# A change to a kernel

A Trainium2 kernel in raw Bass. Each change is traced through the code before it is run; then its result is given, and at the end why.

## The inputs

From the reference program:

~~~python
kernel_name = 'mk_decoder_preln_d2_seqx_r8_7d42bb'
~~~

The reference program's inputs, by name, type and shape:

~~~text
x: float32 [2, 512, 128]
ctx_1024: float32 [2, 77, 128]
L0_attn_Wq: float32 [128, 128]
L0_attn_bq: float32 [128]
L0_attn_Wk: float32 [128, 128]
L0_attn_bk: float32 [128]
L0_attn_Wv: float32 [128, 128]
L0_attn_bv: float32 [128]
L0_attn_Wo: float32 [128, 128]
L0_attn_bo: float32 [128]
L0_attn_sample_idx: int32 [256]
L0_xattn_Wq: float32 [128, 128]
L0_xattn_bq: float32 [128]
L0_xattn_Wk: float32 [128, 128]
L0_xattn_bk: float32 [128]
L0_xattn_Wv: float32 [128, 128]
L0_xattn_bv: float32 [128]
L0_xattn_Wo: float32 [128, 128]
L0_xattn_bo: float32 [128]
L0_ffn_router_weight: float32 [16, 128]
L0_ffn_e_bias: float32 [16]
L0_ffn_gate_w: float32 [16, 64, 128]
L0_ffn_up_w: float32 [16, 64, 128]
L0_ffn_down_w: float32 [16, 128, 64]
L0_ffn_sh_gate_w: float32 [128, 128]
L0_ffn_sh_up_w: float32 [128, 128]
L0_ffn_sh_down_w: float32 [128, 128]
L1_attn_w_r: float32 [128, 128]
L1_attn_w_k: float32 [128, 128]
L1_attn_w_v: float32 [128, 128]
L1_attn_w_g: float32 [128, 128]
L1_attn_w_o: float32 [128, 128]
L1_attn_time_maa_k: float32 [128]
L1_attn_time_maa_v: float32 [128]
L1_attn_time_maa_r: float32 [128]
L1_attn_time_maa_g: float32 [128]
L1_attn_time_decay: float32 [16]
L1_attn_time_faaaa: float32 [16]
L1_attn_ln_g: float32 [128]
L1_attn_ln_b: float32 [128]
L1_xattn_W_q: float32 [128, 128]
L1_xattn_b_q: float32 [128]
L1_xattn_W_k: float32 [128, 128]
L1_xattn_b_k: float32 [128]
L1_xattn_W_v: float32 [128, 128]
L1_xattn_b_v: float32 [128]
L1_xattn_W_o: float32 [128, 128]
L1_xattn_b_o: float32 [128]
L1_ffn_router_w: float32 [4, 128]
L1_ffn_rn_g: float32 [128]
L1_ffn_rn_b: float32 [128]
L1_ffn_w1: float32 [4, 128, 256]
L1_ffn_ln_g: float32 [4, 256]
L1_ffn_ln_b: float32 [4, 256]
L1_ffn_w2: float32 [4, 256, 128]
L1_ffn_on_g: float32 [128]
L1_ffn_on_b: float32 [128]
~~~

## The kernel

This version passes the check below. Parts that the changes do not touch are left out, as marked.

~~~python
from contextlib import ExitStack
import concourse.bass as bass
from concourse import mybir
ALU = mybir.AluOpType
ACT = mybir.ActivationFunctionType
AXX = mybir.AxisListType.X
F32 = mybir.dt.float32
BF16 = mybir.dt.bfloat16
F32R = mybir.dt.float32r
I32 = mybir.dt.int32
U32 = mybir.dt.uint32
P = 128
D = 128
B, S = 2, 512
T = B * S
NT = T // P
CB = S // P
H, HD = 16, 8
# ... lines 19 to 21 left out
G = H // 4
NC = 77
NCP = NC + 1
HK = H * NC
NB = -(-HK // P)
VW = D + H
CW = 103
KP = 3 * CW
E, EG = 16, 4
# ... lines 31 to 39 stand in the diff
        "td", "rn_g", "rn_b", "hn_g", "hn_b"]
COL = {n: i for i, n in enumerate(COLS)}
NCOL = len(COLS) + 16
ROWS = ["a_bv", "a_bo", "x0_bv", "x0_bo", "x1_bv", "x1_bo", "on_g", "on_b"]
# ... lines 44 to 47 left out
def build(nc, x, sidx, consts, small, selx, bdx, cols, rows, wa, wb, ctxt, wm, rw, wr, tdrow, urow, w1, w2, rwf, ebias, out):
    with ExitStack() as ctx:
        def sb(name, shape, dt=F32):
            return ctx.enter_context(nc.sbuf_tensor(name, shape, dt))
        made = {}
        def s(name):
            if name not in made:
                made[name] = ctx.enter_context(nc.semaphore(name))
            return made[name]
        ps = ctx.enter_context(nc.psum_tensor("ps", [P, 8, 512], F32))
        cst = sb("cst", [P, 6 * P + 512])
        ident, ones, inv_s = cst[:, 0:P], cst[:, P:2 * P], cst[:, 2 * P:3 * P]
# ... lines 60 to 73 left out
        wm_sb = sb("wm_sb", [P, 3 * NM * P])
# ... lines 75 to 77 left out
        rw_sb = sb("rw_sb", [P, E + FE])
# ... lines 79 to 88 left out
        def w(n):
            for names, t in ((WA, wa_sb), (WB, wb_sb), (WR, wr_sb)):
                if n in names:
                    i = names.index(n)
                    return t[:, i * P:(i + 1) * P]
        x_tm = sb("x_tm", [P, NT, D])
        xn_tm = sb("xn_tm", [P, NT, D])
        xnT = sb("xnT", [P, B, S + 1])
        KT = sb("KT", [P, B, S])
        V_tm = sb("V_tm", [P, NT, D])
        attnT = sb("attnT", [P, B, S])
        big = sb("big", [P, 8192])
        sel_sb = KT[:, 0, :].bitcast(BF16)
        QT = big[:, 7168:8192].rearrange("p (b n) -> p b n", b=B)
        aux = sb("aux", [P, 4096])
# ... lines 104 to 113 left out
        Qp_f, Qp = sb2("Qp", [P, G, T])
        bd_f, bd = sb2("bd", [P, 4096])
# ... lines 116 to 136 left out
        def xnchunk(c):
            return xnT[:, c // CB, 1 + (c % CB) * P:1 + (c % CB + 1) * P]
# ... lines 139 to 173 left out
        dgt = attnT[:, 1, 0:256].rearrange("p (n d) -> p n d", n=8)
        dg = attnT[:, 1, 256:512].rearrange("p (n d) -> p n d", n=8)
        QTx = Qh_f
        NPT = 12
        PTx = [aux[:, i * S:(i + 1) * S] for i in range(8)] + [big[:, 4096 + i * S:4096 + (i + 1) * S] for i in range(4)]
        rsx = big[:, 6144:6656]
        NAT_BANK = ((0, 2, 6, 0, 2, 6, 0, 2), (6, 4, 6, 4, 6, 4, 6, 4))
        MAX_BANK = (4, 7)
        MASK_PARTS = ((0, 0, 0, 103, 0), (1, 0, 103, 128, 0), (1, 25, 0, 78, 1), (2, 0, 78, 128, 1), (2, 50, 0, 53, 2))
        V_BANK, SUM_BANK, OUT_BANK = (4, 6), (5, 7), (5, 4)
        sg = sb("sg", [P, NT, E])
        sc = sb("sc", [P, NT, E])
        rt = aux[:, 2048:2560].rearrange("p (c n) -> p c n", c=NT)
        masked = sb("masked", [P, NT, E + 4])
        struck = sb("struck", [P, NT, E + 4])
# ... lines 189 to 199 stand in the diff
        KTr = Ql_f
        Pr = big[:, 4096:8192].rearrange("p (i h t) -> p i h t", i=2, h=H)
        Rw = aux[:, 0:1024].rearrange("p (b n) -> p b n", b=B)
        Ktm = aux[:, 1024:2048].rearrange("p (c n) -> p c n", c=NT)
        GT = aux[:, 2048:3072].rearrange("p (b n) -> p b n", b=B)
        Vx = big[:, 0:4096].rearrange("p (i h n) -> p i h n", i=2, h=H)
        gv = sb("gv", [P, B, CB * H])
        gn = sb("gn", [P, B, CB * H])
        gy = sb("gy", [P, B, CB * H])
        gx = [attnT[:, 0, :], KT[:, 0, :]]
        yc = aux[:, 3072:4096].rearrange("p (b n) -> p b n", b=B)
# ... lines 211 to 213 left out
        sq = xn_tm[:, :, :].rearrange("p (b c) d -> p b (c d)", b=B)
        hn = [t.rearrange("p (c n) -> p c n", n=FE * FH) for t in
              (big[:, 0:4096], Wtab[:, :, :].rearrange("p h n -> p (h n)"),
               Qp_f[:, :, :].rearrange("p g t -> p (g t)")[:, 0:2 * FE * FH])]
# ... lines 218 to 231 left out
        def _(sp):
            for b in range(B):
                sp.dma_start(x_tm[:, b * CB:(b + 1) * CB, :], x_v[:, b * CB:(b + 1) * CB, :]).then_inc(s(f"x_in{b}"), 16)
                if b == 0:
                    sp.dma_start(cst[:, :], consts).then_inc(s("in_first"), 16)
                    sp.dma_start(sidx_i, sidx).then_inc(s("in_first"), 16)
                    sp.dma_start(sm[:, :], small).then_inc(s("in_first"), 16)
            sp.dma_start(wa_sb[:, :], wa).then_inc(s("in_attn"), 16)
            sp.dma_start(colsb[:, :], cols).then_inc(s("in_attn"), 16)
            sp.dma_start(rowsb[:, :], rows).then_inc(s("in_attn"), 16)
            sp.dma_start(ctxT[:, :, :], ctxt).then_inc(s("in_ctx"), 16)
            sp.dma_start(wb_sb[:, :], wb).then_inc(s("in_ctx"), 16)
            for c, r0, p0, p1, n in MASK_PARTS:
                sp.dma_start(headsum[r0:r0 + p1 - p0, c, :], bdx[p0:p1, n, 0:32]).then_inc(s("in_ctx"), 16)
            sp.dma_start(tdr[:, :], tdrow).then_inc(s("in_ctx"), 16)
            sp.dma_start(ur[:, :], urow).then_inc(s("in_ctx"), 16)
            sp.dma_start(rw_sb[:, 0:E], rw).then_inc(s("in_moe"), 16)
            sp.dma_start(eb_sb[:, :], ebias).then_inc(s("in_moe"), 16)
            sp.dma_start(wm_sb[:, :], wm).then_inc(s("in_moe"), 16)
            sp.dma_start(wr_sb[:, :], wr).then_inc(s("in_last"), 16)
# ... lines 252 to 258 stand in the diff
                sp.wait_ge(s("final"), b + 1)
                sp.dma_start(out_v[:, b * CB:(b + 1) * CB, :], otm[:, b * CB:(b + 1) * CB, :]).then_inc(s("stored"), 16)
            sp.wait_ge(s("stored"), 16 * B)
        def wait_x(eng, k, c):
            if k == 0:
                eng.wait_ge(s(f"x_in{c // CB}"), 16)
            else:
                eng.wait_ge(s("x_up"), NT * (k - 1) + c + 1)
        @block.tensor
        def _(pe):
            mm, tr = nc.tensor.matmul, nc.tensor.transpose
# ... lines 270 to 275 stand in the diff
                        pe.wait_ge(s(sem), NT * k + CB * b + j + 1)
                        i = tr(ps[:, bank + b, j * P:(j + 1) * P], xn_tm[:, CB * b + j, :], ident)
                    i.then_inc(s(out_sem), 1)
            pe.wait_ge(s("filled"), 1)
            keep_warm(24, 0)
            pe.wait_ge(s("in_first"), 16 * 3)
            ln_transpose(0)
            pe.wait_ge(s("ohs"), 1)
            for b in range(B):
                for c in range(CB):
                    i = mm(ps[:, b, 0:NS], xn_tm[:, CB * b + c, :], ohs[:, c, :], start=(c == 0), stop=(c == CB - 1))
# ... lines 287 to 291 left out
            for b in range(B):
                pe.wait_ge(s("xnT"), b + 1)
                mm(ps[:, 4 + b, :], w("a_q"), xnT[:, b, 1:S + 1], start=True, stop=True).then_inc(s("a_q_ps"), 1)
            for b in range(B):
                mm(ps[:, b, :], w("a_k"), xnT[:, b, 1:S + 1], start=True, stop=True).then_inc(s("a_k_ps"), 1)
# ... lines 297 to 441 left out
            def context(l, k):
                L = f"x{l}"
# ... lines 444 to 446 left out
                for b in range(B):
                    pe.wait_ge(s("xnT"), 2 * k + b + 1)
                    mm(ps[:, 4 + b, :], w(f"{L}_q"), xnT[:, b, 1:S + 1], start=True, stop=True).then_inc(s("x_q_ps"), 1)
# ... lines 450 to 452 left out
                def natural(b, r):
                    j, u = r // 2, r % 2
                    bank, done = NAT_BANK[b][r], 16 * l + 8 * b
# ... lines 456 to 466 left out
                    for v in range(2):
                        rows = slice(32 * (2 * u + v), 32 * (2 * u + v) + 32)
# ... lines 469 to 475 left out
                def scores(b, c, g):
                    n, rows, cols = 12 * b + 4 * c + g, slice(32 * g, 32 * g + 32), slice(c * CW, (c + 1) * CW)
# ... lines 478 to 483 left out
                    mm(ps[0:CW, g, :], Kbd[rows, l, b, cols], QTx[rows, b, :], start=True, stop=False)
                    mm(ps[0:CW, g, :], indT[rows, cols], mneg[rows, b, :], start=False, stop=True).then_inc(s("x_st_ps"), 1)
                def values(b, c):
# ... lines 487 to 494 left out
                        mm(ps[32 * g:32 * g + 32, SUM_BANK[b], :], headsum[0:CW, c, :], PTx[n % NPT][0:CW, :], start=(c == 0),
                           stop=(c == 2)).then_inc(s("x_sum"), 1)
                    for g in range(G):
# ... lines 498 to 510 stand in the diff
                        max_transpose(0, (r - 3) // 2)
                max_transpose(0, 3)
                for g in range(G):
# ... lines 514 to 525 left out
                for c in range(3):
                    for g in range(G):
                        scores(1, c, g)
                    if c < 2:
# ... lines 530 to 596 stand in the diff
            keep_warm(3, 4)
            pe.wait_ge(s("in_last"), 16 * 2)
            def r_project_r(b):
# ... lines 600 to 609 left out
            def r_project_rows(b):
# ... lines 611 to 613 left out
                else:
                    pe.wait_ge(s("xnT"), 8)
# ... lines 616 to 631 left out
            def r_scores(c):
# ... lines 633 to 635 left out
                for q in range(4):
                    rows = slice(32 * q, 32 * q + 32)
                    if c >= 1:
                        pe.wait_ge(s("r_p"), 4 * (c - 1) + q + 1)
                    mm(ps[:, q, :], KTr[rows, b, ts], Rbd[rows, b, :, ts], start=True, stop=True).then_inc(s("r_s_ps"), 1)
# ... lines 641 to 670 left out
            def r_spread(b):
                pe.wait_ge(s("r_rs"), b + 1)
                for j in range(CB):
                    i = mm(ps[:, 6 + b, j * P:(j + 1) * P], gx[b][:, j * P:(j + 1) * P],
                           ident, start=True, stop=True)
# ... lines 676 to 704 left out
            r_spread(0)
            r_mean(1)
            r_variance(1)
# ... lines 708 to 714 stand in the diff
            keep_warm(3, 0)
            pe.wait_ge(s("in_late"), 16 * 2)
            pe.wait_ge(s("xnT"), 12)
            def f_hidden(c):
# ... lines 719 to 721 left out
                for v in range(2):
                    i = mm(ps[:, HB[c % 3] + v, :], xnchunk(c), w1_sb[:, v * 512:(v + 1) * 512], start=True, stop=True)
# ... lines 724 to 750 left out
            ln_transpose(0, sem="hn2", out_sem="hnT_ps", bank=4)
# ... lines 752 to 754 left out
            for c in range(NT):
                i = mm(ps[:, 5, c * FE:(c + 1) * FE], hnT[:, c // CB, (c % CB) * P:(c % CB + 1) * P],
                       rw_sb[:, E:E + FE], start=True, stop=True)
# ... lines 758 to 766 left out
            f_down(0)
            f_turn(1, range(8))
            f_down(1)
# ... lines 770 to 775 stand in the diff
                        act.wait_ge(s("filled"), 2)
                    act.wait_ge(s("xnT_ps"), 2 * k + b + 1)
                    A(xnT[:, b, 1:S + 1], ps[:, 6 + b, :], ACT.Copy).then_inc(s("xnT"), 1)
            ln_copy(0)
            for b in range(B):
                act.wait_ge(s("xsamp_ps"), b + 1)
                A(xsamp[:, b, :], ps[:, b, 0:NS], ACT.Copy).then_inc(s("xsamp"), 1)
            act.wait_ge(s("in_attn"), 16 * 3)
            for b in range(B):
                act.wait_ge(s("ks_ps"), b + 1)
                A(KsT[:, b, :], ps[:, 2 + b, 0:NS], ACT.Identity, bias=col("a_bk")).then_inc(s("ks"), 1)
            for b in range(B):
                act.wait_ge(s("ks"), b + 1)
                A(Ksh[:, b, :], KsT[:, b, :], ACT.Copy).then_inc(s("ksh"), 1)
            for b in range(B):
                act.wait_ge(s("a_q_ps"), b + 1)
                A(QT[:, b, :], ps[:, 4 + b, :], ACT.Identity, bias=col("a_bq")).then_inc(s("a_q"), 1)
                act.wait_ge(s("a_q"), b + 1)
                A(Qh[:, b, :], QT[:, b, :], ACT.Copy).then_inc(s("a_qh"), 1)
# ... lines 795 to 804 left out
            def query_rows(m):
                act.wait_ge(s("a_pk_ps"), m + 1)
                A(Qp[:, m % G, (m // G) * S:(m // G + 1) * S], ps[:, 6, :], ACT.Copy).then_inc(s("a_qp"), 1)
            key_blocks(0)
            query_rows(0)
            for b in range(B):
                act.wait_ge(s("a_k_ps"), b + 1)
                A(KT[:, b, :], ps[:, b, :], ACT.Identity, bias=col("a_bk")).then_inc(s("a_k"), 1)
            def pre_copies():
                for i, (l, kind) in enumerate(PRE_ORDER):
                    act.wait_ge(s("pre_ps"), i + 1)
                    if kind == "k":
                        act.wait_ge(s("bkm"), 2)
                        src = ps[:, 6, 0:B * NCP].rearrange("p (b n) -> p b n", b=B)[:, :, 0:NC]
# ... lines 819 to 825 left out
            for n in range(B * G * CB):
# ... lines 827 to 833 left out
                elif n in QROWS_AT:
                    b = QROWS_AT.index(n)
                    act.wait_ge(s("a_qt_ps"), b + 1)
                    A(Qh[:, b, :], ps[:, 6, :], ACT.Copy).then_inc(s("a_qth"), 1)
                if n == 5:
                    act.wait_ge(s("in_ctx"), 16 * 9)
                    A(lamr[:, :], tdr[:, :], ACT.Exp).then_inc(s("lam"), 1)
                    A(lamc[:, 0:1], col("td"), ACT.Exp).then_inc(s("lam"), 1)
                if n == 13:
                    act.wait_ge(s("lam_ok"), 4)
                    A(rpow[:, :], trow, ACT.Exp, scale=lamc[:, 1:2]).then_inc(s("tabs"), 1)
                    A(kpow[:, :], lamr[:, :], ACT.Exp, scale=ncol).then_inc(s("tabs"), 1)
                    A(w128, lamc[:, 1:2], ACT.Exp, scale=float(P)).then_inc(s("tabs"), 1)
                if n == 21:
                    act.wait_ge(s("gap"), 1)
                    A(Wtab[:, :, :], Wtab[:, :, :], ACT.Exp, scale=-1.0).then_inc(s("wexp"), 1)
            act.wait_ge(s("mT_ps"), 1)
            A(MT[:, 0, :], ps[0:32, 6, :], ACT.Copy).then_inc(s("mT"), 1)
            act.wait_ge(s("vm_ps"), B)
            A(Vmb[:, :, :].rearrange("p b d -> p (b d)"), ps[:, 2, 0:2 * P], ACT.Copy).then_inc(s("vm"), 1)
            A(Vmc[:, :], ps[:, 2, 256:256 + B], ACT.Copy).then_inc(s("vm"), 1)
            for n in range(B * G + 1):
                if n < B * G:
# ... lines 857 to 859 left out
                    A(Pa[:, n % 2, :], ps[:, n % 2, :], ACT.Exp, bias=nb[:, n:n + 1], scale=ASCALE,
                      accum_out=rsum[:, n:n + 1]).then_inc(s("a_exp"), 1)
                m = n - 1
                if m >= 0:
# ... lines 864 to 866 left out
                    A(PTa[:, m % 2, :], ps[:, 2 + m % 2, :], ACT.Copy).then_inc(s("pta"), 1)
            for b in range(B):
                act.wait_ge(s("ao_ps"), b + 1)
                A(attnT[:, b, :], ps[:, 6 + b, :], ACT.Identity, bias=Vmc[:, b:b + 1]).then_inc(s("a_at"), 1)
            def context(l, k):
                L = f"x{l}"
                ln_copy(k)
                for b in range(B):
                    act.wait_ge(s("x_q_ps"), 2 * l + b + 1)
                    A(QTx[:, b, :], ps[:, 4 + b, :], ACT.Identity, bias=col(f"{L}_bq")).then_inc(s("x_qt"), 1)
# ... lines 877 to 882 stand in the diff
                    if n >= NPT:
                        act.wait_ge(s("x_sum"), 24 * l + n - NPT + 1)
                        act.wait_ge(s("x_pv"), 24 * l + n - NPT + 1)
                    A(PTx[n % NPT][0:CW, :], ps[0:CW, n % 4, :], ACT.Exp, scale=ASCALE).then_inc(s("x_exp"), 1)
# ... lines 887 to 901 stand in the diff
                ts = slice(h * 256, (h + 1) * 256)
                act.wait_ge(s("r_pj_ps"), 4 * b + 1)
                for j in range(4):
                    i = A(Rbd[:, b, j, ts], ps[:, 4, ts], ACT.Copy, scale=gm[:, j:j + 1])
                i.then_inc(s("rbd"), 1)
            def r_keys(b):
                act.wait_ge(s("r_pj_ps"), 4 * b + 2)
                A(KTr[:, b, :], ps[:, (5, 7)[b], :], ACT.Copy).then_inc(s("r_kt"), 1)
            def r_values(b):
                act.wait_ge(s("r_pj_ps"), 4 * b + 4)
                A(V_tm[:, CB * b:CB * b + CB, :], ps[:, (6, 7)[b], :].rearrange("p (c d) -> p c d", c=CB),
                  ACT.Copy).then_inc(s("r_vt"), 1)
            def r_gates(b):
                act.wait_ge(s("r_gp_ps"), b + 1)
                A(GT[:, b, :], ps[:, 4, :], ACT.Silu).then_inc(s("r_g"), 1)
            def r_sum(b):
                act.wait_ge(s("y_ps"), 4 * CB * (b + 1))
                A(yc[:, b, :], ps[:, 6 + b, :], ACT.Copy).then_inc(s("r_y"), 1)
            def r_deviation(b):
                act.wait_ge(s("r_var"), b + 1)
                A(gn[:, b, :], gv[:, b, :], ACT.Sqrt).then_inc(s("r_sd"), 1)
# ... lines 923 to 939 left out
            for b in range(B):
                act.wait_ge(s("hnT_ps"), b + 1)
                A(hnT[:, b, :], ps[:, 4 + b, :], ACT.Identity, scale=col("rn_g"), bias=col("rn_b")).then_inc(s("hnT"), 1)
# ... lines 943 to 958 left out
            A(fsm[:, :, :], fsm[:, :, :], ACT.Exp).then_inc(s("fexp"), 1)
# ... lines 960 to 968 left out
        def _(dve):
            V = nc.vector
            chain = [0]
            def link(ins):
                chain[0] += 1
                ins.then_inc(s("dve_chain"), 1)
                dve.wait_ge(s("dve_chain"), chain[0])
            def ln_stats(k, b):
                cs = range(CB * b, CB * b + CB)
                for c in cs:
                    wait_x(dve, k, c)
                    i = V.bn_stats(st[:, c, :], x_tm[:, c, :])
                link(i)
                for c in cs:
                    i = V.bn_aggr(mv[:, c, :], st[:, c, :])
                link(i)
                V.tensor_scalar(veps[:, CB * b:CB * b + CB], mv[:, CB * b:CB * b + CB, 1], 1e-5, None,
                                ALU.add).then_inc(s("veps"), 1)
            def ln_norm(k, b):
                dve.wait_ge(s("rstd"), 2 * k + b + 1)
                for c in range(CB * b, CB * b + CB):
                    V.tensor_scalar(xn_tm[:, c, :], x_tm[:, c, :], mv[:, c, 0:1], rstd[:, c:c + 1],
                                    ALU.subtract, ALU.mult).then_inc(s("xn"), 1)
# ... lines 992 to 1039 left out
            V.tensor_tensor(Mx[:, :, :, :], Mx[:, :, :, :],
                            ps[:, 7, 0:NT * H].rearrange("p (b c h) -> p c b h", b=B, c=CB), ALU.subtract).then_inc(s("m"), 1)
# ... lines 1042 to 1097 left out
            def context(l, xbk, after):
                def take_max(b, r):
                    j, u = r // 2, r % 2
                    bank = NAT_BANK[b][r]
                    dve.wait_ge(s("x_s_ps"), 2 * (16 * l + 8 * b + r + 1))
                    V.tensor_reduce(mxp[:, b, j, 64 * u:64 * u + 64:HD].rearrange("p (v h) -> p v h", v=2),
                                    ps[:, bank:bank + 2, 0:4 * NC].rearrange("p v (h n) -> p v h n", n=NC),
                                    AXX, ALU.max).then_inc(s("x_mx"), 1)
                def normalise(b, halves):
                    dve.wait_ge(s("x_sum"), 24 * l + 12 * b + 12)
                    for h in halves:
                        half_of = slice(h * 256, h * 256 + 256)
                        src, r = ps[:, SUM_BANK[b], half_of], rsx[:, half_of]
                        if l == 0:
                            link(V.tensor_scalar(r, src, 1e-9, None, ALU.add))
                            src = r
                        link(V.reciprocal(r, src))
                        if h == 0:
                            dve.wait_ge(s("x_pv"), 24 * l + 12 * b + 12)
                        V.tensor_tensor(attnT[:, b, half_of], ps[:, V_BANK[b], half_of], r, ALU.mult).then_inc(s("x_at"), 1)
                def add_output(b):
                    dve.wait_ge(s("x_op_ps"), 4 * l + 2 * b + 2)
                    dve.wait_ge(s("xb"), xbk + b + 1)
                    cs = slice(CB * b, CB * b + CB)
                    V.tensor_tensor(x_tm[:, cs, :], ps[:, OUT_BANK[b], :].rearrange("p (c d) -> p c d", c=CB), x_tm[:, cs, :],
                                    ALU.add).then_inc(s("x_up"), CB)
                dve.wait_ge(s("x_init"), 1)
                for b in range(B):
                    for r in range(8):
                        take_max(b, r)
                normalise(0, (0, 1))
                add_output(0)
                ln_stats(after, 0)
# ... lines 1131 to 1145 stand in the diff
            V.tensor_tensor(r4(0), s4[:, :, :, 0], s4[:, :, :, 1], ALU.max)
            V.tensor_tensor(r4(1), s4[:, :, :, 0], s4[:, :, :, 1], ALU.min)
            V.tensor_tensor(r4(2), s4[:, :, :, 2], s4[:, :, :, 3], ALU.max)
            link(V.tensor_tensor(r4(3), s4[:, :, :, 2], s4[:, :, :, 3], ALU.min))
            V.tensor_tensor(r4(4), r4(0), r4(2), ALU.max)
            V.tensor_tensor(r4(5), r4(0), r4(2), ALU.min)
# ... lines 1152 to 1162 stand in the diff
                other = vals.unsqueeze(2).broadcast_to([P, NT, cnt, cnt])
                bm = before.unsqueeze(1).broadcast_to([P, NT, cnt, cnt])
                V.tensor_tensor(t1, other, me, ALU.is_gt)
                link(V.tensor_tensor(t2, other, me, ALU.is_equal))
                link(V.tensor_tensor(t2, t2, bm, ALU.mult))
                link(V.tensor_tensor(t1, t1, t2, ALU.add))
                link(V.reduce_sum(dst, t1, AXX))
# ... lines 1170 to 1176 stand in the diff
                                 r4(1).unsqueeze(3).broadcast_to([P, NT, EG, 4]), ALU.mult))
# ... lines 1178 to 1231 stand in the diff
                ln_stats(3, b)
            ln_norm(3, 0)
            ln_norm(3, 1)
            for b in range(B):
                dve.wait_ge(s("xnT"), 2 * 3 + b + 1)
                V.tensor_tensor(xx[:, b, :], xnT[:, b, 0:S], xnT[:, b, 1:S + 1], ALU.subtract).then_inc(s("mix"), 1)
                dve.wait_ge(s("mix"), 4 * b + 1)
                for i, n in ((2, "maa_r"), (0, "maa_k"), (1, "maa_v")):
                    V.scalar_tensor_tensor(out=mixes[:, i, b, :], in0=xx[:, b, :], scalar=col(n), in1=xnT[:, b, 1:S + 1],
                                           op0=ALU.mult, op1=ALU.add).then_inc(s("mix"), 1)
            def r_decay_queries(b):
                dve.wait_ge(s("rbd"), 2 * b + 2)
                V.tensor_tensor(Rw[:, b, :].rearrange("p (c t) -> p c t", c=CB), ps[:, 4, :].rearrange("p (c t) -> p c t", c=CB),
                                rpow[:, :].unsqueeze(1).broadcast_to([P, CB, P]), ALU.mult).then_inc(s("r_kv"), 1)
            def r_decay_keys(b):
                dve.wait_ge(s("r_pj_ps"), 4 * b + 3)
                V.tensor_tensor(Ktm[:, CB * b:CB * b + CB, :], ps[:, (7, 4)[b], :].rearrange("p (c d) -> p c d", c=CB),
                                kpow[:, :].unsqueeze(1).broadcast_to([P, CB, D]), ALU.mult).then_inc(s("r_kv"), 1)
# ... lines 1250 to 1258 left out
            def r_variance(b):
                dve.wait_ge(s("r_var_ps"), b + 1)
                V.tensor_scalar(gv[:, b, :], ps[:, 6 + b, 0:CB * H], 1.0 / HD, 64e-5, ALU.mult, ALU.add).then_inc(s("r_var"), 1)
# ... lines 1262 to 1313 left out
            def add_recurrence(b):
                dve.wait_ge(s("r_op_ps"), b + 1)
                cs = slice(CB * b, CB * b + CB)
                V.tensor_tensor(x_tm[:, cs, :], ps[:, 4 + b, :].rearrange("p (c d) -> p c d", c=CB), x_tm[:, cs, :],
                                ALU.add).then_inc(s("x_up"), CB)
            add_recurrence(0)
            ln_stats(4, 0)
            r_gate(1)
            ln_norm(4, 0)
# ... lines 1323 to 1329 stand in the diff
                for c in cs:
                    i = V.bn_stats(st[:, c, :], xn_tm[:, c, :])
                link(i)
                for c in cs:
# ... lines 1334 to 1337 left out
            dve.wait_ge(s("xnT_ps"), 12)
            for b in range(B):
                dve.wait_ge(s("rstd"), 2 * 6 + b + 1)
                for c in range(CB * b, CB * b + CB):
                    V.tensor_scalar(xn_tm[:, c, :], xn_tm[:, c, :], mv[:, c, 0:1], rstd[:, c:c + 1],
                                    ALU.subtract, ALU.mult).then_inc(s("hn2"), 1)
# ... lines 1344 to 1352 left out
            def f_shift(c):
# ... lines 1354 to 1357 left out
                V.tensor_scalar(hn[c][:, e * FH:(e + 1) * FH], ps[:, HB[c % 3] + 1, FH:2 * FH], fmv[:, c, e, 0:1],
                                frs[:, c, e:e + 1], ALU.subtract, ALU.mult).then_inc(s("f_hv"), 1)
            def f_combine(c):
                dve.wait_ge(s("f_o_ps"), c + 1)
                bank = ps[:, 6 + c % 2, :]
# ... lines 1363 to 1376 left out
            V.tensor_tensor(fsm[:, :, :], lg, f1[:, :].unsqueeze(2).broadcast_to([P, NT, FE]),
                            ALU.subtract).then_inc(s("fsub"), 1)
# ... lines 1379 to 1419 left out
        def _(pool):
            Gp = nc.gpsimd
            def inv_std(k):
                for b in range(B):
                    pool.wait_ge(s("veps"), 2 * k + b + 1)
                    sl = slice(CB * b, CB * b + CB)
                    Gp.tensor_tensor(rstd[:, sl], veps[:, sl], half[:, 0:CB], ALU.pow).then_inc(s("rstd"), 1)
            def with_bias(k, name):
                for b in range(B):
                    pool.wait_ge(s("xn"), NT * k + CB * (b + 1))
# ... lines 1430 to 1432 left out
            def repeat_context():
# ... lines 1434 to 1436 left out
                Gp.memset(ctx4[:, :, 4 * NC:KP], 0.0).then_inc(s("ctxrep"), 1)
            def prepare_blocks():
                Gp.memset(mxp[:, :, :, :], 0.0)
                Gp.memset(indT[:, 4 * NC:KP].bitcast(F32), 0.0)
                Gp.memset(Kbd[:, :, :, 4 * NC:KP], 0.0).then_inc(s("x_init"), 1)
            def value_blocks(l):
                for b in range(B):
                    pool.wait_ge(s("pre"), 3 * l + 2 + b)
                    v = Vst[0:CW, l, b, :, :]
                    Gp.tensor_tensor(v, v, row(f"x{l}_bv")[0:CW].unsqueeze(1).broadcast_to([CW, 3, P]), ALU.add).then_inc(s("vb"), 1)
                    pool.wait_ge(s("vb"), 2 * l + b + 1)
                    v = v.rearrange("p c (g n) -> p c g n", g=G)
                    Gp.tensor_tensor(v, v, headsum[0:CW, :, :].unsqueeze(2).broadcast_to([CW, 3, G, 32]), ALU.mult).then_inc(s("vbdx"), 1)
            Gp.memset(half[:, :], -0.5).then_inc(s("filled"), 1)
            Gp.memset(xnT[:, :, 0:1], 0.0).then_inc(s("filled"), 1)
            Gp.memset(sel4[:, :, :].bitcast(F32), 0.0).then_inc(s("filled"), 1)
            pool.wait_ge(s("filled"), 1)
            inv_std(0)
            pool.wait_ge(s("in_first"), 16 * 3)
            pool.wait_ge(s("filled"), 3)
# ... lines 1457 to 1466 left out
            Gp.tensor_scalar(lamr[:, :], lamr[:, :], 3.0e38, None, ALU.min).then_inc(s("lam_ok"), 1)
            Gp.tensor_scalar(lamc[:, 0:1], lamc[:, 0:1], 3.0e38, None, ALU.min).then_inc(s("lam_ok"), 1)
            pool.wait_ge(s("lam_ok"), 2)
            Gp.tensor_scalar(lamc[:, 1:2], lamc[:, 0:1], -1.0, None, ALU.mult).then_inc(s("lam_ok"), 2)
            Gp.tensor_tensor(Wtab[:, :, :], gapT.unsqueeze(1).broadcast_to([P, H, P]),
                             lamr[:, ::HD].unsqueeze(2).broadcast_to([P, H, P]), ALU.mult).then_inc(s("gap"), 1)
# ... lines 1473 to 1475 left out
            Gp.memset(Vx[:, :, :, :], 0.0).then_inc(s("filled"), 1)
            pool.wait_ge(s("wexp"), 1)
            Gp.tensor_tensor(Wtab[:, :, :], Wtab[:, :, :], causal.unsqueeze(1).broadcast_to([P, H, P]),
                             ALU.mult).then_inc(s("wmask"), 1)
# ... lines 1480 to 1486 stand in the diff
            def mix_gate(b):
                pool.wait_ge(s("mix"), 4 * (b + 1))
                pool.wait_ge(s("r_kv"), 2)
                Gp.tensor_tensor(mixes[:, 3, b, :], xx[:, b, :], col("maa_g").broadcast_to([P, S]), ALU.mult).then_inc(s("mix_gx"), 1)
                pool.wait_ge(s("mix_gx"), b + 1)
                Gp.tensor_tensor(mixes[:, 3, b, :], mixes[:, 3, b, :], xnT[:, b, 1:S + 1], ALU.add).then_inc(s("mix_g"), 1)
            for c in range(NT):
# ... lines 1494 to 1497 left out
                Gp.tensor_copy(big[:, o:o + H * (P + HD)].rearrange("p (h n) -> p h n", h=H)[:, :, 0:HD],
                               V_tm[:, c, :].rearrange("p (h d) -> p h d", h=H)).then_inc(s("vx"), 1)
# ... lines 1500 to 1506 left out
            for c in range(NT):
                pool.wait_ge(s("f_ve"), c + 1)
                Gp.tensor_tensor(frs[:, c, :], fve[:, c, :], half[:, 0:FE], ALU.pow).then_inc(s("f_rs"), 1)
            with_bias(5, "on_b")
            inv_std(7)
def kernel(**inputs):
# ... lines 1513 to 1539 left out
    selx = np.zeros((P, 8, P), f)
# ... lines 1541 to 1543 left out
    selx = selx.reshape(P, -1).astype(ml_dtypes.bfloat16)
# ... lines 1545 to 1550 left out
    rows = every(np.concatenate([a[A0 + "bv"], a[A0 + "bo"], a[X0 + "bv"], a[X0 + "bo"], a[X1 + "b_v"], a[X1 + "b_o"],
# ... lines 1552 to 1575 left out
~~~

## The check

Each version is built for the chip and then run in the instruction-level simulator with its race detector on. The run must end, and the outputs must be finite and agree with the reference within bounds. A version can fail by a data race, a semaphore race, a deadlock, NaN or inf, wrong values, a read of memory that it has not written, or a refusal by the build. The simulator fills memory that was never written with NaN and refuses most reads of bytes that still belong to an earlier tile. The race detector takes semaphore waits and drains, with what follows from them, as order. Queue order serves between TensorE's matmuls and transposes, except in the row-tile case below; on another engine it does not order a compute instruction's write after an earlier compute instruction's read, whatever the distance. It also counts as data races, when nothing orders them, two engines on one PSUM bank and 32-partition quadrant, reads included; two matmuls from different row tiles of one tiling mode into one bank and quadrant; and two Pool instructions in which different Q7 cores both read or both write the same 16 partitions, the cores being counted from each operand's start partition. A wait on an engine's compute instruction covers its earlier compute instructions. Most reads of SBUF or PSUM bytes last written under another tensor's name are refused, padding included.

## Change 1, to the kernel above

~~~diff
--- before.py
+++ after.py
@@ -31,9 +31,6 @@
 NM = 9
 FE, FH = 4, 256
 NEG = -3.0e38
-AHEAD = 7
-BEFORE = 5
-NHS = 8
 STRUCK = 2 * NEG / 3
 ASCALE = HD ** -0.5
 COLS = ["a_bq", "a_bk", "x0_bq", "x0_bk", "x1_bq", "x1_bk", "maa_k", "maa_v", "maa_r", "maa_g",
@@ -189,11 +186,13 @@
         top8 = sb("top8", [P, NT, 8])
         rank = sb("rank", [P, NT, E])
         den = sb("den", [P, NT])
-        comb = sb("comb", [P, NT, E])
-        combr = bd_f[:, 0:512].bitcast(BF16)
-        cr = aux[0:E, 0:S]
-        crb = sb("crb", [E, S], BF16)
-        hs = big[:, 8192 - NHS * S:8192].rearrange("p (i n) -> p i n", i=NHS)
+        comb = bd_f[:, 2560:3584].rearrange("p (c q n) -> p c q n", c=NT, q=4)
+        combT = aux[:, 3072:4096].rearrange("p (b n) -> p b n", b=B)
+        pairsel = sb("pairsel", [P, 2 * P])
+        hs = [Qp_f[:, i // 2, (i % 2) * S:(i % 2 + 1) * S] for i in range(8)] + [bd_f[:, 0:S]] + \
+             [big[:, 4096 + i * S:4096 + (i + 1) * S] for i in range(8)] + [bd_f[:, 2048:2048 + S]]
+        GU_BANK = ((0, 2), (1, 3), (6, 7))
+        W_BANK = (1, 3, 0, 2)
         xx = Qh_f[:, :, :]
         mixes = Qp_f[:, :, :].rearrange("p m (b n) -> p m b n", b=B)
         Rbd = bd_f[:, :].rearrange("p (b j t) -> p b j t", b=B, j=4)
@@ -252,7 +251,8 @@
             sp.dma_start(rw_sb[:, E:E + FE], rwf).then_inc(s("in_last"), 16)
             sp.wait_ge(s("x_up"), NT)
             sp.dma_start(sel_sb, selx).then_inc(s("in_sel"), 16)
-            sp.wait_ge(s("dn_ps"), B * NM)
+            for b in range(B):
+                sp.wait_ge(s(f"dn_ps{b}"), NM)
             sp.dma_start(w1_sb, w1).then_inc(s("in_late"), 16)
             sp.dma_start(w2_sb, w2).then_inc(s("in_late"), 16)
             for b in range(B):
@@ -270,6 +270,11 @@
             def keep_warm(n, bank):
                 for _ in range(n):
                     mm(ps[:, bank, :], const16[:, 0:P], const16[:, 0:512], start=True, stop=True)
+            def turn_batch(k, b, bank):
+                for j in range(CB):
+                    pe.wait_ge(s("xn"), NT * k + CB * b + j + 1)
+                    i = tr(ps[:, bank, j * P:(j + 1) * P], xn_tm[:, CB * b + j, :], ident)
+                i.then_inc(s("xnT_ps"), 1)
             def ln_transpose(k, sem="xn", out_sem="xnT_ps", bank=6):
                 for b in range(B):
                     for j in range(CB):
@@ -498,13 +503,12 @@
                         n = 12 * b + 4 * c + g
                         mm(ps[32 * g:32 * g + 32, V_BANK[b], :], Vst[0:CW, l, b, c, 32 * g:32 * g + 32], PTx[n % NPT][0:CW, :],
                            start=(c == 0), stop=(c == 2)).then_inc(s("x_pv"), 1)
-                def output(b):
-                    for h in range(2):
-                        pe.wait_ge(s("x_at"), 4 * l + 2 * b + (2 if b == 0 else h + 1))
-                        for j in (2 * h, 2 * h + 1):
-                            i = mm(ps[:, OUT_BANK[b], j * P:(j + 1) * P], attnT[:, b, j * P:(j + 1) * P], w(f"{L}_o"),
-                                   start=True, stop=True)
-                        i.then_inc(s("x_op_ps"), 1)
+                def output_half(b, h):
+                    pe.wait_ge(s("x_at"), 4 * l + 2 * b + (2 if b == 0 else h + 1))
+                    for j in (2 * h, 2 * h + 1):
+                        i = mm(ps[:, OUT_BANK[b], j * P:(j + 1) * P], attnT[:, b, j * P:(j + 1) * P], w(f"{L}_o"),
+                               start=True, stop=True)
+                    i.then_inc(s("x_op_ps"), 1)
                 for r in range(8):
                     natural(0, r)
                     if r in (3, 5, 7):
@@ -530,67 +534,91 @@
                         values(0, c + 1)
                 values(1, 0)
                 values(1, 1)
-                output(0)
+                output_half(0, 0)
+                output_half(0, 1)
                 values(1, 2)
-                output(1)
-            context(0, 1)
-            keep_warm(8, 0)
-            pe.wait_ge(s("x_up"), 2 * NT)
-            ln_transpose(2)
-            keep_warm(3, 0)
-            pe.wait_ge(s("in_moe"), 16 * 3)
-            for b in range(B):
-                pe.wait_ge(s("xnT"), 2 * 2 + b + 1)
-                for c in range(CB * b, CB * b + CB):
-                    i = mm(ps[:, 4, c * E:(c + 1) * E], xnchunk(c), rw_sb[:, 0:E], start=True, stop=True)
-            i.then_inc(s("rl_ps"), 1)
+                return output_half
+            output_half = context(0, 1)
+            def moe_pair(n):
+                return n % 2 if n < 5 else (2, 1, 0)[(n - 5) % 3]
             def gate_up(n):
                 b, i = n // NM, n % NM
-                if n >= 2:
+                g, u = GU_BANK[moe_pair(n)]
+                pe.wait_ge(s("xnT"), 2 * 2 + b + 1 if n < 5 else 2 * 2 + 2)
+                if n >= 6:
+                    pe.wait_ge(s("m_h1"), n - 2)
+                elif n in (2, 3, 4):
                     pe.wait_ge(s("m_h1"), n - 1)
-                mm(ps[:, n % 2, :], wm_sb[:, i * P:(i + 1) * P], xnT[:, b, 1:S + 1], start=True,
+                mm(ps[:, g, :], wm_sb[:, i * P:(i + 1) * P], xnT[:, b, 1:S + 1], start=True,
                    stop=True).then_inc(s("g_ps"), 1)
-                mm(ps[:, 2 + n % 2, :], wm_sb[:, (NM + i) * P:(NM + i + 1) * P], xnT[:, b, 1:S + 1], start=True,
+                mm(ps[:, u, :], wm_sb[:, (NM + i) * P:(NM + i + 1) * P], xnT[:, b, 1:S + 1], start=True,
                    stop=True).then_inc(s("u_ps"), 1)
-            def expand(n):
-                b, i = n // NM, n % NM
-                if i < NM - 1:
-                    m = b * (NM - 1) + i
-                    pe.wait_ge(s("combT"), 3 * b + 3)
-                    if m >= 2:
-                        pe.wait_ge(s("m_h2"), m - 1)
-                    mm(ps[:, 4 + m % 2, :], sel_sb[:, i * P:(i + 1) * P], combr[:, b * S:(b + 1) * S], start=True,
-                       stop=True).then_inc(s("w_ps"), 1)
-            def down(n):
-                b, i = n // NM, n % NM
+            def expand(m):
+                q, v, b = m % 4, m // 4 % 2, m // 8
+                pe.wait_ge(s("combT"), b + 1)
+                if m < 4:
+                    pe.wait_ge(s("m_h1"), 16 + m // 2)
+                else:
+                    pe.wait_ge(s("m_h2"), m - 3)
+                rows = slice(32 * q, 32 * q + E)
+                mm(ps[:, W_BANK[q], :], pairsel[rows, v * P:(v + 1) * P], combT[rows, b, :], start=True,
+                   stop=True).then_inc(s("w_ps"), 1)
+            def down(b, i):
+                n = NM * b + i
                 if i < NM - 1:
                     pe.wait_ge(s("m_h2"), b * (NM - 1) + i + 1)
                 else:
-                    pe.wait_ge(s("m_h1"), n + 1)
+                    pe.wait_ge(s("m_h1"), NM * B)
                 for c in range(CB):
-                    r = mm(ps[:, 6 + b, c * P:(c + 1) * P], hs[:, n % NHS, c * P:(c + 1) * P],
-                           wm_sb[:, (2 * NM + i) * P:(2 * NM + i + 1) * P], start=(i == 0 and c == 0),
-                           stop=(i == NM - 1), skip_group_check=True)
-                r.then_inc(s("dn_ps"), 1)
-            NN = B * NM
-            for n in range(BEFORE):
+                    r = mm(ps[:, 6 + b, c * P:(c + 1) * P], hs[n][:, c * P:(c + 1) * P],
+                           wm_sb[:, (2 * NM + i) * P:(2 * NM + i + 1) * P], start=(i == NM - 1 and c == 0),
+                           stop=(i == NM - 2), skip_group_check=True)
+                r.then_inc(s(f"dn_ps{b}"), 1)
+            keep_warm(6, 2)
+            output_half(1, 0)
+            turn_batch(2, 0, 3)
+            pe.wait_ge(s("in_moe"), 16 * 3)
+            gate_up(0)
+            output_half(1, 1)
+            gate_up(1)
+            gate_up(2)
+            gate_up(3)
+            turn_batch(2, 1, 7)
+            gate_up(4)
+            pe.wait_ge(s("xnT"), 2 * 2 + 2)
+            for c in range(NT):
+                i = mm(ps[:, 4, c * E:(c + 1) * E], xnchunk(c), rw_sb[:, 0:E], start=True, stop=True)
+            i.then_inc(s("rl_ps"), 1)
+            for n in range(5, 13):
                 gate_up(n)
-            pe.wait_ge(s("xnT"), 2 * 2 + B)
-            for b in range(B):
-                pe.wait_ge(s("comb"), b + 1)
+            pe.wait_ge(s("comb"), 1)
+            pe.wait_ge(s("m_en"), 1)
+            for b in range(B):
                 for c in range(CB):
-                    i = tr(ps[0:E, 5 + 2 * b, c * P:(c + 1) * P], comb[:, CB * b + c, :], ident)
+                    i = tr(ps[:, 5 - b, c * P:(c + 1) * P], comb[:, CB * b + c, :, :].rearrange("p q n -> p (q n)"), ident)
                 i.then_inc(s("cT_ps"), 1)
-            for n in range(BEFORE, AHEAD):
+            for n in range(13, B * NM):
                 gate_up(n)
-            pe.wait_ge(s("in_sel"), 16)
-            for n in range(NN + 1):
-                if n < NN:
-                    expand(n)
-                if n >= 1:
-                    down(n - 1)
-                if 1 <= n <= NN - AHEAD:
-                    gate_up(n + AHEAD - 1)
+            pe.wait_ge(s("selx"), 1)
+            for m in range(4):
+                expand(m)
+            down(0, NM - 1)
+            for i in range(3):
+                down(0, i)
+            for m in range(4, 8):
+                expand(m)
+            for i in range(3, 7):
+                down(0, i)
+            for m in range(8, 12):
+                expand(m)
+            down(0, 7)
+            down(1, NM - 1)
+            for i in range(3):
+                down(1, i)
+            for m in range(12, 16):
+                expand(m)
+            for i in range(3, 8):
+                down(1, i)
             keep_warm(8, 4)
             pe.wait_ge(s("x_up"), 3 * NT)
             ln_transpose(3)
@@ -708,7 +736,9 @@
             r_output(0)
             r_spread(1)
             r_output(1)
-            context(1, 4)
+            output_half = context(1, 4)
+            output_half(1, 0)
+            output_half(1, 1)
             keep_warm(8, 0)
             pe.wait_ge(s("x_up"), 5 * NT)
             ln_transpose(5)
@@ -770,6 +800,9 @@
         @block.scalar
         def _(act):
             A = nc.scalar.activation
+            def copy_batch(k, b, bank):
+                act.wait_ge(s("xnT_ps"), 2 * k + b + 1)
+                A(xnT[:, b, 1:S + 1], ps[:, bank, :], ACT.Copy).then_inc(s("xnT"), 1)
             def ln_copy(k):
                 for b in range(B):
                     if k == 0 and b == 0:
@@ -877,6 +910,12 @@
                 def negative_max(b):
                     act.wait_ge(s("x_mt_ps"), 2 * l + b + 1)
                     A(mneg[:, b, :], ps[:, MAX_BANK[b], :], ACT.Copy, scale=-1.0).then_inc(s("x_mneg"), 1)
+                if l == 0:
+                    act.wait_ge(s("in_sel"), 16)
+                    for q in range(4):
+                        i = A(pairsel[32 * q:32 * q + E, :].rearrange("p (v n) -> p v n", v=2),
+                              sel_sb[0:E, :].rearrange("p (v q n) -> p v q n", v=2, q=4)[:, :, q, :], ACT.Copy)
+                    i.then_inc(s("selx"), 1)
                 negative_max(0)
                 for n in range(24):
                     act.wait_ge(s("x_st_ps"), 24 * l + n + 1)
@@ -887,15 +926,23 @@
                     if n == 9:
                         negative_max(1)
             context(0, 1)
-            ln_copy(2)
+            def silu(n):
+                act.wait_ge(s("g_ps"), n + 1)
+                g = GU_BANK[n % 2 if n < 5 else (2, 1, 0)[(n - 5) % 3]][0]
+                A(hs[n], ps[:, g, :], ACT.Silu).then_inc(s("m_silu"), 1)
+            copy_batch(2, 0, 3)
+            for n in range(4):
+                silu(n)
+            copy_batch(2, 1, 7)
+            silu(4)
             act.wait_ge(s("rl_ps"), 1)
             A(sg[:, :, :].rearrange("p c e -> p (c e)"), ps[:, 4, 0:NT * E], ACT.Exp, scale=-1.0).then_inc(s("m_en"), 1)
-            def silu(n):
-                act.wait_ge(s("g_ps"), n + 1)
-                if n >= NHS:
-                    act.wait_ge(s("dn_ps"), n - NHS + 1)
-                A(hs[:, n % NHS, :], ps[:, n % 2, :], ACT.Silu).then_inc(s("m_silu"), 1)
-            for n in range(B * NM):
+            for n in range(5, 13):
+                silu(n)
+            for b in range(B):
+                act.wait_ge(s("cT_ps"), b + 1)
+                A(combT[:, b, :], ps[:, 5 - b, :], ACT.Copy).then_inc(s("combT"), 1)
+            for n in range(13, B * NM):
                 silu(n)
             ln_copy(3)
             def r_blocks(b, h):
@@ -1131,15 +1178,27 @@
                 normalise(1, (0,))
                 ln_norm(after, 0)
                 normalise(1, (1,))
-                add_output(1)
-                ln_stats(after, 1)
-                ln_norm(after, 1)
-            context(0, 2, 2)
+                return add_output
+            def product(n):
+                u = GU_BANK[n % 2 if n < 5 else (2, 1, 0)[(n - 5) % 3]][1]
+                dve.wait_ge(s("m_silu"), n + 1)
+                dve.wait_ge(s("u_ps"), n + 1)
+                V.tensor_tensor(hs[n], hs[n], ps[:, u, :], ALU.mult).then_inc(s("m_h1"), 1)
+            add_output = context(0, 2, 2)
+            product(0)
+            add_output(1)
+            ln_stats(2, 1)
+            product(1)
+            ln_norm(2, 1)
+            product(2)
+            product(3)
+            product(4)
             dve.wait_ge(s("m_en"), 1)
             dve.wait_ge(s("in_moe"), 16 * 3)
             link(V.tensor_scalar(sg[:, :, :], sg[:, :, :], 1.0, None, ALU.add))
             link(V.reciprocal(sg[:, :, :], sg[:, :, :]))
             link(V.tensor_tensor(sc[:, :, :], sg[:, :, :], eb_sb[:, :].unsqueeze(1).broadcast_to([P, NT, E]), ALU.add))
+            product(5)
             s4 = sc[:, :, :].rearrange("p c (g e) -> p c g e", g=EG)
             def r4(i):
                 return rt[:, :, 4 * i:4 * i + 4]
@@ -1152,11 +1211,7 @@
             link(V.tensor_tensor(r4(6), r4(1), r4(3), ALU.max))
             link(V.tensor_tensor(r4(5), r4(5), r4(6), ALU.max))
             V.tensor_tensor(r4(7), r4(4), r4(5), ALU.add).then_inc(s("pair_sum"), 1)
-            def product(n):
-                dve.wait_ge(s("m_silu"), n + 1)
-                dve.wait_ge(s("u_ps"), n + 1)
-                V.tensor_tensor(hs[:, n % NHS, :], hs[:, n % NHS, :], ps[:, 2 + n % 2, :], ALU.mult).then_inc(s("m_h1"), 1)
-            product(0)
+            product(6)
             dve.wait_ge(s("pair_sum"), 1)
             def rank_of(vals, cnt, dst, before, t1, t2):
                 me = vals.unsqueeze(3).broadcast_to([P, NT, cnt, cnt])
@@ -1170,7 +1225,7 @@
             c1 = rt[:, :, 32:48].rearrange("p c (a b) -> p c a b", a=4)
             c2 = rt[:, :, 48:64].rearrange("p c (a b) -> p c a b", a=4)
             rank_of(r4(7), 4, r4(0), before4, c1, c2)
-            product(1)
+            product(7)
             link(V.tensor_scalar(r4(1), r4(0), 1.5, None, ALU.is_lt))
             link(V.memset(masked[:, :, E:E + 4], NEG))
             link(V.tensor_tensor(masked[:, :, 0:E].rearrange("p c (g e) -> p c g e", g=EG), s4,
@@ -1178,54 +1233,36 @@
             for c in range(NT):
                 i = V.max(top8[:, c, :], masked[:, c, :])
             link(i)
-            product(2)
+            product(8)
             link(V.memset(top8[:, :, 4:8], NEG))
             for c in range(NT):
                 i = V.match_replace(struck[:, c, :], top8[:, c, :], masked[:, c, :], STRUCK)
             link(i)
-            product(3)
+            product(9)
             link(V.tensor_scalar(rank[:, :, :], struck[:, :, 0:E], STRUCK, None, ALU.is_equal))
             link(V.tensor_tensor(rank[:, :, :], rank[:, :, :], sg[:, :, :], ALU.mult))
             link(V.reduce_sum(den[:, :], rank[:, :, :], AXX))
             link(V.tensor_scalar(den[:, :], den[:, :], 1e-20, None, ALU.add))
             link(V.reciprocal(den[:, :], den[:, :]))
             link(V.tensor_scalar(den[:, :], den[:, :], 2.5, None, ALU.mult))
-            V.tensor_tensor(comb[:, :, :], rank[:, :, :], den[:, :].unsqueeze(2).broadcast_to([P, NT, E]),
-                            ALU.mult).then_inc(s("comb"), 2)
             dve.wait_ge(s("filled"), 5)
-            def split_weights(b):
-                src, bs = ps[0:E, 5 + 2 * b, :], slice(b * S, (b + 1) * S)
-                dve.wait_ge(s("cT_ps"), b + 1)
-                V.tensor_copy(combr[0:E, bs], src).then_inc(s("combT"), 1)
-                dve.wait_ge(s("combT"), 3 * b + 1)
-                link(V.tensor_tensor(cr[0:E, :], src, combr[0:E, bs], ALU.subtract))
-                V.tensor_copy(combr[32:32 + E, bs], cr[0:E, :]).then_inc(s("combT"), 1)
-                link(V.tensor_copy(crb[0:E, :], cr[0:E, :]))
-                V.tensor_tensor(combr[64:64 + E, bs], cr[0:E, :], crb[0:E, :], ALU.subtract).then_inc(s("combT"), 1)
+            V.tensor_tensor(comb[:, :, :, 0:E], rank[:, :, :].unsqueeze(2).broadcast_to([P, NT, 4, E]),
+                            den[:, :].unsqueeze(2).unsqueeze(3).broadcast_to([P, NT, 4, E]), ALU.mult).then_inc(s("comb"), 1)
+            for n in range(10, B * NM):
+                product(n)
             dve.wait_ge(s("wmask"), 1)
             dve.wait_ge(s("in_ctx"), 16 * 9)
             def add_bonus(h):
                 V.scalar_tensor_tensor(out=Wtab[:, h, :], in0=ident, scalar=ur[:, h:h + 1], in1=Wtab[:, h, :],
                                        op0=ALU.mult, op1=ALU.add)
-            product(4)
-            split_weights(0)
-            for n in range(5, AHEAD - 2):
-                product(n)
-            for n in range(B * NM):
-                b, i = n // NM, n % NM
-                if n == 4:
-                    split_weights(1)
-                if 1 <= n <= H:
-                    add_bonus(n - 1)
-                if n + AHEAD - 2 < B * NM:
-                    product(n + AHEAD - 2)
-                if i < NM - 1:
-                    m = b * (NM - 1) + i
-                    dve.wait_ge(s("m_h1"), n + 1)
-                    dve.wait_ge(s("w_ps"), m + 1)
-                    V.tensor_tensor(hs[:, n % NHS, :], hs[:, n % NHS, :], ps[:, 4 + m % 2, :], ALU.mult).then_inc(s("m_h2"), 1)
-            for b in range(B):
-                dve.wait_ge(s("dn_ps"), NM * (b + 1))
+            for m in range(B * (NM - 1)):
+                n = m // (NM - 1) * NM + m % (NM - 1)
+                dve.wait_ge(s("m_h1"), n + 1)
+                dve.wait_ge(s("w_ps"), m + 1)
+                V.tensor_tensor(hs[n], hs[n], ps[:, W_BANK[m % 4], :], ALU.mult).then_inc(s("m_h2"), 1)
+                add_bonus(m)
+            for b in range(B):
+                dve.wait_ge(s(f"dn_ps{b}"), NM)
                 cs = slice(CB * b, CB * b + CB)
                 V.tensor_tensor(x_tm[:, cs, :], ps[:, 6 + b, :].rearrange("p (c d) -> p c d", c=CB), x_tm[:, cs, :],
                                 ALU.add).then_inc(s("x_up"), CB)
@@ -1323,7 +1360,10 @@
             add_recurrence(1)
             ln_stats(4, 1)
             ln_norm(4, 1)
-            context(1, 4, 5)
+            add_output = context(1, 4, 5)
+            add_output(1)
+            ln_stats(5, 1)
+            ln_norm(5, 1)
             for b in range(B):
                 cs = range(CB * b, CB * b + CB)
                 dve.wait_ge(s("xn"), 5 * NT + CB * (b + 1))
@@ -1480,7 +1520,7 @@
             inv_std(1)
             pool.wait_ge(s("x_mx"), 2)
             with_bias(1, "x0_bo")
-            Gp.memset(combr, 0.0).then_inc(s("filled"), 1)
+            Gp.memset(comb[:, :, :, E:32], 0.0).then_inc(s("filled"), 1)
             inv_std(2)
             inv_std(3)
             pool.wait_ge(s("filled"), 5)
~~~

### Trace

1. Hunks in order.
- Constants AHEAD, BEFORE and NHS go.
- `comb` moves to bd_f[2560:3584] as [P,8,4,32]; `combT` is aux[3072:4096]; `pairsel` is new; `hs` becomes 18 buffers in Qp_f, bd_f and big; `GU_BANK` and `W_BANK` are new.
- SP waits on `dn_ps0` and `dn_ps1`.
- PE gains `turn_batch`; context returns `output_half`; the MoE schedule is rewritten.
- Context 1 calls both output halves itself.
- ACT gains `copy_batch`, the `pairsel` copies, and a new silu and `combT` order.
- DVE interleaves products with `add_output(1)` and the routing, and `split_weights` goes.
- Pool clears the padding of `comb` instead of `combr`.

2. Space: `pairsel` adds 1024 B. The old `comb` (512 B) and `crb` (1024 B) leave, so the total shrinks. Other uses of the removed names or of `dn_ps` could sit only in left-out lines.

3. Buffers. hs[0..7] fill Qp_f, hs[8] is bd_f[0:512], hs[9..16] are big[4096:8192], and hs[17] is bd_f[2048:2560]. `comb` begins at 2560, so it is disjoint. Could `silu(9)` overwrite PTx[8] at big 4096? It waits g_ps 10, and that matmul follows all `values` on PE. hs[13] covers rsx (6144:6656). The last rsx reader, `normalise(1,(1,))`, precedes `ln_norm(2,1)`, whose xn reaches gate_up(5) through xnT 6. Both are ordered. combT covers PTx[6] and PTx[7], also read before. rt (aux 2048:2560) does not meet it.

4. Start of MoE on PE. `keep_warm(6, 2)` writes bank 2, where ACT exp n=22 reads. The last `values(1, 2)` consumes PTx of n=20..23; its waits are among left-out lines, but it needs those exps finished. `output_half(1,0)` waits x_at 3, bank 4; bank 4's V values for b=0 were read before x_at 2. `turn_batch(2,0,3)` waits xn 17..20 and writes bank 3, last read by exp n=23. gate_up(0) waits xnT 5 and uses banks 0 and 2. gate_up(1) uses 1 and 3; bank 3's reader is `copy_batch(2,0,3)`, which gives xnT 5. No conflict arises.

5. Does the early interleave deadlock? DVE runs `ln_norm(2,0)`, `normalise(1,(1,))`, product(0). product(0) needs silu(0), then gate_up(0), then xnT 5, from work already issued. `add_output(1)` needs x_op_ps 4 from `output_half(1,1)`, which comes before gate_up(1). product(1) needs gate_up(1), which has no m_h1 wait. gate_up(2) needs m_h1 1 and gate_up(3) needs 2, both given before `ln_norm(2,1)`. Only then does PE reach `turn_batch(2,1,7)`. ACT does silu 0..3 before `copy_batch(2,1,7)`, the same order. gate_up(4) needs m_h1 3 from product(2), after ln_norm. Pool's `inv_std(2)` supplies rstd: batch 0's does not depend on MoE, and batch 1's needs nothing past product(0) and `add_output(1)`. The chain moves.

6. Banks 7 and 4. Bank 7 held SUM for b=1; DVE read it before the ln_norm whose xn the turn waits on. The router writes bank 4 after that turn, thus after `add_output(1)` read bank 4. gate_up(5) takes 6 and 7: bank 6's V was read by then, and bank 7's copy is what raises xnT to 6.

7. Pair rotation. Pairs for n=0..17 are 0,1,0,1,0,2,1,0,2,1,0,2,1,0,2,1,0,2. n=6 reuses n=3 and waits m_h1 4; n=7 reuses n=4 and waits 5; n=12 reuses 9 and waits 10; n=17 reuses 14 and waits 15. Each product waits m_silu for its n, so the g reader is covered too.

8. Routing. PE gate_up(12) needs product(9), which DVE issues before `comb`. Then PE waits comb 1. The transposes write bank 5 (last read by `add_output(0)`) and bank 4 (read by sg's Exp, covered by m_en 1). ACT reaches the combT copies after silu(12), which depends only on gate_up(12). gate_up(13) waits m_h1 11 from product(10), after `comb`. product(13) needs silu(13), after the combT copies, whose cT_ps precedes gate_up(13). No cycle.

9. Is the padding written? Transposes read all 128 columns of `comb`. Columns 0:16 of each q come from DVE and 16:32 from `Gp.memset(comb[:, :, :, E:32], 0.0)`. DVE waits filled 5, which includes that memset, before raising comb, so PE inherits the order. Visible increments are half, xnT, sel4, Vx and this one: five. Shapes: rank and den both broadcast to [P,8,4,16]. The memset follows x_mx 2, after self-attention. The bd_f range is wider than before, and hidden users cannot be excluded, but printed later ones (Rbd) come after MoE.

10. `pairsel`. ACT waits in_sel 16; SP issues that DMA after x_up 8, which self-attention gives before context 0, so ACT cannot block it. The source index is 4v+q, and expand(m) uses q=m%4, v=m//4%2, so expert slot m%8 is right. Copies read partitions 0:16 and write 32q:32q+16, starts at multiples of 32. PE waits selx. Only rows that expand reads are written. The host fill of selx rows 0:16 is left out; the old product with weights' high parts in rows 0:16 used them.

11. Expand. Operands start at 32q, so these are row tiles. The Trainium skill's PSUM page forbids different row tiles in one bank at once; W_BANK[q] gives each row tile its own bank. First uses: banks 1 and 3 wait m_h1 16 (product 15, last of pair 1); banks 0 and 2 wait 17 (product 16). m=4 waits m_h2 1, m=15 waits 12, each the product that read that bank. Both operands are fp32, so the bf16 split is not needed.

12. Down. It begins with i=8 and waits m_h1 18, freeing 6 and 7 from n=17. The start flag is on i=8, c=0 only; the skill's PSUM page says this clears the bank's bits, so c=1..3 overwrite at first and later i add. Stop is on i=7, the last. Order: downs 0..2 need m_h2 3, supplied by expands 0..3; downs 3..6 need 7 from expands 4..7; expands 8..11 need 5..8, all below what expand 7 permits; the last down needs 16. Nine increments reach each dn_ps. The finish waits 9 per batch, and bank 7 work does not touch bank 6.

13. Afterwards. `keep_warm(8, 4)` follows combT 2, so bank 4's reader is done. `add_bonus` still runs 16 times. SP waits for both dn counts before loading w1. Mixes and Rbd overwrite hs only after x_up 24. Context 1 keeps its former order on PE and DVE. MoE's write to x_tm after ln_norm's read is ordered through xn, PE and dn_ps.

14. Forecast: no failure is found. The riskiest new access is the row-tiled expand into banks just used by gate_up, closed by `pe.wait_ge(s("m_h1"), 16 + m // 2)`. The remaining doubt is hidden use of bd_f, Qp_f or a removed name. The version should pass.

Verdict before the run: it passes the check (chance of passing: 84 in 100).

### Result

The version passed the check. It also gave the right result on a Trainium2 chip.

## Why change 1 passed

A near version failed with a data race:

~~~text
RaceCondition: Serialization hazard (Pool instruction with Q7 core 2 writing SBUF partitions 32-47 then Pool instruction with Q7 core 0 writing SBUF partitions 32-47): the earlier instruction is Pool instruction #42 and engine Pool is only synchronized with Pool instructions through #39 when the current instruction issues; two Q7 cores both reading, or both writing, the same 16 SBUF partitions at the same time can corrupt data and hang the Pool engine (seen on trn2 hardware). Make the Pool engine wait for the earlier instruction's completion before it issues the current one.
Earlier instruction:
[cut]
~~~

From that version to this one:

~~~diff
--- before.py
+++ after.py
@@ -911,4 +911,10 @@
                     act.wait_ge(s("x_mt_ps"), 2 * l + b + 1)
                     A(mneg[:, b, :], ps[:, MAX_BANK[b], :], ACT.Copy, scale=-1.0).then_inc(s("x_mneg"), 1)
+                if l == 0:
+                    act.wait_ge(s("in_sel"), 16)
+                    for q in range(4):
+                        i = A(pairsel[32 * q:32 * q + E, :].rearrange("p (v n) -> p v n", v=2),
+                              sel_sb[0:E, :].rearrange("p (v q n) -> p v q n", v=2, q=4)[:, :, q, :], ACT.Copy)
+                    i.then_inc(s("selx"), 1)
                 negative_max(0)
                 for n in range(24):
@@ -1516,9 +1522,4 @@
             with_bias(1, "x0_bo")
             Gp.memset(comb[:, :, :, E:32], 0.0).then_inc(s("filled"), 1)
-            pool.wait_ge(s("in_sel"), 16)
-            for q in range(4):
-                i = Gp.tensor_copy(pairsel[32 * q:32 * q + E, :].rearrange("p (v n) -> p v n", v=2),
-                                   sel_sb[0:E, :].rearrange("p (v q n) -> p v q n", v=2, q=4)[:, :, q, :])
-            i.then_inc(s("selx"), 1)
             inv_std(2)
             inv_std(3)
~~~

The easiest place to break was the filling of `pairsel`. Its four copies write partitions `32 * q:32 * q + E`, while neighbouring Pool work, such as `Gp.memset(comb[:, :, :, E:32], 0.0)`, starts at partition 0 and spans all 128.

The deciding rule comes from the message and the check. Pool's Q7 cores are counted from each operand's start partition, and two cores may not both write the same 16 partitions unless Pool waits for the earlier instruction.

In the near version, `pool.wait_ge(s("in_sel"), 16)` waited for a DMA, not for Pool's own work. In an instruction starting at 0, core 2 writes 32-47. In the q=1 copy, core 0 writes 32-47. That is the printed pair. Instruction #42 is likely the `comb` memset; the later one is the q=1 `Gp.tensor_copy`, the only one of the removed Pool copies whose output starts at partition 32. Pool was synchronized only through #39.

This version issues the copies as `A(pairsel[...], ...)` on ScalarE, which has no Q7 cores. `act.wait_ge(s("in_sel"), 16)` orders the source. The last copy raises `selx`, and PE's `pe.wait_ge(s("selx"), 1)` covers all four. The DMA waits only for `x_up` 8, given before context 0, so ACT does not block it. The printed Pool memset that remains starts at partition 0, like its printed neighbours.

The trace in hindsight. Step 10 decided it for ordering: it closed the `in_sel` and `selx` waits and the start partitions of the copies. It did not ask what the choice of engine avoids, and no step tested the new Pool memset against the Q7 core rule. Step 12 is false in a detail: "all below what expand 7 permits". Expands 8..11 need `m_h2` 5..8, and expand 7 permits 8, so the last is equal, not below; the order still holds. Step 1 is also inexact where it says that context 1 calls both output halves itself: `context(1, 4)` returns `output_half`, and the code after it makes the two calls, which leaves the order unchanged. Steps 2, 4, 9, 10 and 14 leaned on left-out lines (uses of removed names, waits in `values`, users of bd_f, the host fill). The pass settles those doubts, and the chip result was right too.

To carry over. When small copies to partitions 32, 64 or 96 sit on Pool beside instructions starting at 0, count the Q7 cores from each operand's start and look for a wait that covers Pool's own earlier instruction, or a drain; a wait on a DMA does not by itself supply it.
